# A change to a kernel

A Trainium2 kernel in raw Bass. Each change is traced through the code before it is run; then its result is given, and at the end why.

## The inputs

From the reference program:

~~~python
kernel_name = 'mk_lm_tower_d1_tok_ids1024_r4_3b31d1'
~~~

The reference program's inputs, by name, type and shape:

~~~text
x: int32 [8, 512]
L0_tok_W: float32 [50257, 256]
L0_attn_WQ_w: float32 [256, 256]
L0_attn_WQ_b: float32 [256]
L0_attn_WK_w: float32 [256, 256]
L0_attn_WK_b: float32 [256]
L0_attn_WV_w: float32 [256, 256]
L0_attn_WV_b: float32 [256]
L0_attn_Wo_w: float32 [256, 256]
L0_attn_Wo_b: float32 [256]
L0_ffn_router_w: float32 [256, 8]
L0_ffn_w1: float32 [8, 256, 256]
L0_ffn_w2: float32 [8, 256, 256]
L0_ffn_shared_gate_up: float32 [256, 512]
L0_ffn_shared_down: float32 [256, 256]
L0_ffn_shared_gate_w: float32 [256, 1]
~~~

## The kernel

This version passes the check below. Parts that the changes do not touch are left out, as marked.

~~~python
from contextlib import ExitStack
import concourse.bass as bass
from concourse import mybir
F32 = mybir.dt.float32
F32R = mybir.dt.float32r
BF16 = mybir.dt.bfloat16
I32 = mybir.dt.int32
U32 = mybir.dt.uint32
ALU = mybir.AluOpType
ACT = mybir.ActivationFunctionType
AX = mybir.AxisListType
P = 128
NB, T, D = 8, 512, 256
H, DK = 16, 16
E, F = 8, 256
TB, DC = T // P, D // P
HH = 4
HG = H // HH
CH = E + 1
STEPS = 12
LOOP_FIRST = 2
HALF = DK // 2
TERMS_Q = (0, 0, 1, 0, 2, 1)
TERMS_K = (0, 1, 0, 2, 0, 1)
NT = len(TERMS_Q)
KS = NT * DK
KM = KS + 3
LOADS = 2 * NT * 16
EPS = 1e-5
NEG = -3.0e38
SCALE = 1.0 / DK ** 0.5
MAX_FILLS = ((3,), (2,), (0, 1))
NF = HH * len(MAX_FILLS)
ROUND_KEYS = ((0,), (1,), (2, 3))
NR = len(ROUND_KEYS)
MOE_LAST = 4 * CH + 1
def max_fills(i):
    if i >= 8:
        return []
    return [3 * (i // 2) + 2] if i % 2 else [3 * (i // 2), 3 * (i // 2) + 1]
def moe_step(s, i):
    return (-2, STEPS * 3 + i - 3) if s == 0 else (-1, STEPS * (s - 1) + i - 3)
# ... lines 43 to 69 left out
class Round:
    def __init__(self, t, fixed=None):
        self.t = t
        n = t if fixed is None else fixed
        self.n = n
        self.nxt = 0 <= n + 1 < NB
        self.att = 0 <= n < NB
        self.epi = 0 <= n - 1 < NB
        self.tail = 0 <= n - 2 < NB
        self.has = {1: self.nxt, 0: self.att, -1: self.epi, -2: self.tail}
    def count(self, per, d, k):
        if isinstance(self.t, int):
            return min(max((self.t + d) * per + k, 0), NB * per)
        assert (LOOP_FIRST + d) * per + k > 0
        return self.t * per + (d * per + k)
    def held(self, eng, per, d, k):
        value = self.count(per, d, k)
        return value if isinstance(value, int) else eng.snap(eng.to_reg(value))
def lm_block_kernel(nc, x, table, pe, cos, sin2, wqkv, bqkv, wo, bo, wr, w1, w2, wgu, wdn, out, loop):
    ctx = ExitStack()
    with ctx:
        def sb(name, shape, dt=F32):
            return ctx.enter_context(nc.sbuf_tensor(name, shape, dt))
        def bank(name, n=1):
            return ctx.enter_context(nc.psum_tensor(name, [P, n, 512], F32))
        def sem(name):
            return ctx.enter_context(nc.semaphore(name))
        parts_dram = nc.dram_tensor("qk_parts", (3, 4, P, T), BF16, kind="Internal").ap()
        base_dram = nc.dram_tensor("pe_plus_bias", (T, D), F32, kind="Internal").ap()
# ... lines 99 to 126 left out
        x2_h, x2_l = sb("x2_h", [P, DC, T], F32R), sb("x2_l", [P, DC, T], F32R)
        hid = sb("hid", [P, 2, T])
        cb = sb("cb", [P, 2, T])
        parts = sb("parts", [P, 3, 4, 2 * P], BF16)
        q_terms = sb("q_terms", [P, HG, HH, T], BF16)
# ... lines 132 to 180 left out
        s_rt = sem("s_rt"); s_lg = sem("s_lg"); s_ex = sem("s_ex"); s_cw = sem("s_cw"); s_ct = sem("s_ct")
        s_ce = sem("s_ce"); s_sp = sem("s_sp"); s_cb = sem("s_cb")
        s_up = sem("s_up"); s_th = sem("s_th"); s_gx = sem("s_gx"); s_gs = sem("s_gs"); s_g = sem("s_g"); s_gh = sem("s_gh")
        s_gl = sem("s_gl"); s_dn = sem("s_dn")
        s_ye = sem("s_ye"); s_yt = sem("s_yt"); s_fin = sem("s_fin"); s_out = sem("s_out")
        READ = {"plain": (s_mr, HG * NF), "router": (s_lg, 3), "heads": (s_on, HG), "weights": (s_ce, 1),
                "spread": (s_cb, CH), "maxima": (s_me, HG)}
        USES = ring_uses()
        def ring_bank(use):
            return USES.index(use) % 2
# ... lines 191 to 204 left out
        def rounds(eng, body):
            for n in range(-1, LOOP_FIRST):
                body(Round(n))
            if loop:
                with eng.Fori(LOOP_FIRST, NB - 1) as t:
                    body(Round(t, fixed=3))
            else:
                for n in range(2, NB - 1):
                    body(Round(n))
            for n in (NB - 1, NB, NB + 1):
                body(Round(n))
        def seq(ap, r, d):
            if isinstance(r.t, int):
                return ap[r.t + d:r.t + d + 1]
            return ap[bass.ds(r.t + d, 1)]
        def weight_pieces():
            cut = []
            def rows(w):
                return w.rearrange("(c p) n -> p c n", p=P)
# ... lines 224 to 235 left out
        def stage(n, width):
            flat = h1[:].rearrange("p k d -> p (k d)")[:, 512 * (n % 2):512 * (n % 2) + width]
            return flat if width == 512 and weight_shape(n) == 1 else flat.rearrange("p (c n) -> p c n", c=DC)
        def weight_shape(n):
            return 1 if len(weight_pieces()[n][1].shape) == 2 else 2
# ... lines 241 to 286 left out
            def load_terms(r, d, g):
                stored, scored = r.held(sp, 32, d, 32), r.held(sp, HG * STEPS, d - 1, STEPS * (g + 1))
                sp.wait_ge(s_pw, stored)
                sp.wait_ge(s_sf, scored)
                rows = slice((g % 2) * 64, (g % 2) * 64 + 64)
                for j in range(NT):
                    for c, terms, dst in ((0, TERMS_Q, q_terms), (2, TERMS_K, k_terms)):
                        sp.dma_start(dst[DK * j:DK * (j + 1), g, :, :],
                                     parts_dram[terms[j], c + g // 2, rows, :].rearrange("(h i) t -> i h t", i=DK))\
                            .then_inc(s_terms[g], 16)
# ... lines 297 to 299 left out
        def _(pe_eng):
            t_eng = pe_eng
            def product(dst, lh, ll, rh, rl, first, last):
                t_eng.matmul(dst, lh, rh, start=first, stop=False, skip_group_check=True)
                t_eng.matmul(dst, lh, rl, start=False, stop=False, skip_group_check=True)
                return t_eng.matmul(dst, ll, rh, start=False, stop=last, skip_group_check=True)
            def plain_scores(r, d, g, f):
                head = f // len(MAX_FILLS)
                use = ("plain", d, NF * g + f)
                t_eng.wait_ge(s_terms[g], r.count(LOADS, d, LOADS))
                t_eng.wait_ge(*ring_free(r, use))
                off = 0
                for qb in MAX_FILLS[f % len(MAX_FILLS)]:
                    last = t_eng.matmul(ring[:, ring_bank(use), off:off + (qb + 1) * P], q_terms[0:KS, g, head, qb * P:(qb + 1) * P],
                                        k_terms[0:KS, g, head, 0:(qb + 1) * P], start=True, stop=True)
                    off += (qb + 1) * P
                last.then_inc(s_mf, 1)
            def scores(r, g, i):
                t_eng.wait_ge(s_mrow[g], r.count(48, 0, 48))
                t_eng.wait_ge(s_exp, r.count(HG * STEPS, 0, STEPS * g + i))
                off = 0
                for kb in ROUND_KEYS[i // HH]:
                    n = T - kb * P
                    last = t_eng.matmul(bank_s[:, 0, off:off + n], k_terms[0:KM, g, i % HH, kb * P:(kb + 1) * P],
                                        q_terms[0:KM, g, i % HH, kb * P:T], start=True, stop=True)
                    off += n
                last.then_inc(s_sf, 1)
# ... lines 327 to 342 left out
            def turn(dst, src, last_sem):
                for c in range(DC):
                    for k in range(TB):
                        last = t_eng.transpose(dst[:, c, k * P:(k + 1) * P], src[:, k, c * P:(c + 1) * P], ident[:])
                last.then_inc(last_sem, 1)
            def qkv(r, k):
# ... lines 349 to 353 left out
                t_eng.wait_ge(s_h1, r.count(1, -1, 1))
                t_eng.wait_ge(s_gx, r.count(2 * CH, -2, 2 * CH))
                t_eng.wait_ge(s_qk, r.count(n, 1, k))
                t_eng.wait_ge(s_vn, r.count(n, 1, k))
# ... lines 358 to 364 left out
            def turn_qk(r, k):
# ... lines 366 to 374 left out
                for c in range(4):
                    last = t_eng.transpose(bank_y[:, k % 2, c * P:(c + 1) * P], cb[:, 0, c * P:(c + 1) * P], ident[:])
                last.then_inc(s_qt, 1)
            def experts(r, d, m, part):
                c, k = m // 4, m % 4
                half = k // 2
                if part == 0 and m == 2:
                    spread_weights(r, d, 0)
                if k % 2 == 0 and c < CH:
                    i = 2 * c + half
                    if part == 0:
                        free = i if c == 0 or (c == 1 and half == 0) else i - 1
                        t_eng.wait_ge(s_gx, r.count(2 * CH, d, free))
                    if part == 0 and i == 0:
                        t_eng.wait_ge(s_x2h, r.count(2, d, 2))
                        t_eng.wait_ge(s_x2l, r.count(2, d, 2))
                        t_eng.wait_ge(s_qk, r.count(TB, d + 2, TB))
                        t_eng.wait_ge(s_vn, r.count(TB, d + 2, TB))
                        t_eng.wait_ge(s_h1, r.count(1, d, 1))
                        if r.n <= 1:
                            t_eng.wait_ge(s_wl, len(weight_pieces()))
                    cols = slice(half * P, half * P + P)
                    dc = part
                    if c == 0:
                        product(bank_fg[:, 0, :], wgu_h[:, dc, cols], wgu_l[:, dc, cols], x2_h[:, dc, :], x2_l[:, dc, :],
                                dc == 0, dc == DC - 1)
                        up = slice(F + half * P, F + half * P + P)
                        last = product(bank_fg[:, 1, :], wgu_h[:, dc, up], wgu_l[:, dc, up], x2_h[:, dc, :], x2_l[:, dc, :],
                                       dc == 0, dc == DC - 1)
                    else:
                        last = product(bank_fg[:, half, :], w1_h[:, dc, c - 1, cols], w1_l[:, dc, c - 1, cols],
                                       x2_h[:, dc, :], x2_l[:, dc, :], dc == 0, dc == DC - 1)
                    if part == 1:
                        last.then_inc(s_up, 1)
                if k % 2 == 1:
                    cc, half = (c - 1, 1) if k == 1 else (c, 0)
                    if 0 <= cc < CH:
                        i = 2 * cc + half
                        if part == 0:
                            t_eng.wait_ge(s_gl, r.count(2 * CH, d, i + 1))
                        if part == 0 and i == 0:
                            t_eng.wait_ge(s_pr, r.count(TB, d + 2, TB))
                            t_eng.wait_ge(s_ph, r.count(TB, d + 2, TB))
                        dd = part
                        cols = slice(dd * P, dd * P + P)
                        wh, wl = (wdn_h[:, half, cols], wdn_l[:, half, cols]) if cc == 0 else \
                                 (w2_h[:, half, cc - 1, cols], w2_l[:, half, cc - 1, cols])
                        last = product(bank_y[:, dd, :], wh, wl, a_h[:, half, :], a_l[:, half, :], i == 0, i == 2 * CH - 1)
                        if part == 1:
                            last.then_inc(s_dn, 1)
                if part == 1 and k == 3 and c + 1 < CH:
                    spread_weights(r, d, c + 1)
            def spread_weights(r, d, c):
                t_eng.wait_ge(s_ce, r.count(1, d, 1))
                t_eng.wait_ge(*ring_free(r, ("spread", d, c)))
                t_eng.matmul(ring[:, ring_bank(("spread", d, c)), :], spread[:, (c + CH - 1) % CH, :], cw_rows[:], start=True, stop=True)\
                    .then_inc(s_sp, 1)
            def body(r):
                for s in range(4):
                    for i in range(STEPS):
                        d, m = moe_step(s, i)
                        plain_d = 1 if s == 3 else 0
                        fills = max_fills(i) if r.has[plain_d] else []
                        moe = r.has[d] and 0 <= m <= MOE_LAST
                        if len(fills) == 2:
                            plain_scores(r, plain_d, (s + 1) % HG, fills[0])
                        if moe:
                            experts(r, d, m, 0)
                        if i == 0 and r.has[-1 if s == 0 else 0]:
                            probs_v(r, -1 if s == 0 else 0, (s - 1) % HG, 2)
                        if r.att and i in (5, 9):
# ... lines 446 to 450 left out
                        if moe:
                            experts(r, d, m, 1)
                        if len(fills) == 2:
                            plain_scores(r, plain_d, (s + 1) % HG, fills[1])
                        if i == 3 and r.has[-1 if s == 0 else 0]:
                            hd, g = (-1, 3) if s == 0 else (0, s - 1)
                            t_eng.wait_ge(s_oe, r.count(HG, hd, g + 1))
# ... lines 458 to 460 left out
                            last.then_inc(s_ot, 1)
                        if i == 9 and r.has[plain_d]:
                            g = (s + 1) % HG
                            t_eng.wait_ge(s_mc, r.count(4 * HG, plain_d, 4 * g + 4))
# ... lines 465 to 470 left out
                        if s == 0 and i == 5 and r.epi:
                            t_eng.wait_ge(s_on, r.count(HG, -1, HG))
                            t_eng.wait_ge(s_gx, r.count(2 * CH, -2, 2 * CH))
                            t_eng.wait_ge(s_qk, r.count(TB, 0, TB))
                            t_eng.wait_ge(s_vn, r.count(TB, 0, TB))
                            turn(bank_fg, o_tok, s_ott)
                        if s == 0 and i == 6 and r.tail:
                            t_eng.wait_ge(s_ye, r.count(1, -2, 1))
                            for k in range(TB):
                                for dd in range(DC):
                                    off = (k % 2) * D + dd * P
                                    last = t_eng.transpose(bank_y[:, k // 2, off:off + P], hid[:, dd, k * P:(k + 1) * P], ident[:])
                            last.then_inc(s_yt, 1)
                        if s == 0 and i == 7 and r.epi:
# ... lines 485 to 537 left out
        def _(act):
            def split_weight(n):
                _, hi, _, width = weight_pieces()[n]
                if n < FIRST_PIECES:
                    act.wait_ge(s_wd[n % 2], 16 * (n // 2 + 1))
                else:
                    act.wait_ge(s_we[n % 2], 16 * ((n - FIRST_PIECES) // 2 + 1))
                nc.scalar.activation(hi, stage(n, width), ACT.Copy).then_inc(s_wh, 1)
            for n in range(FIRST_PIECES):
                split_weight(n)
            def experts(r, d, m):
                c, k = m // 4, m % 4
                i = 2 * c + k // 2
                if k % 2 == 1 and c < CH:
                    act.wait_ge(s_up, r.count(2 * CH, d, i + 1))
                    act.wait_ge(s_gl, r.count(2 * CH, d, i - 1))
                    if i < 2:
                        act.wait_ge(s_gl, r.count(2 * CH, d - 1, 2 * CH))
                    if i < 2:
                        act.wait_ge(s_rot, r.count(TB, d + 2, TB))
                    if i < 2:
                        act.wait_ge(s_yt, r.count(1, d - 1, 1))
                    nc.scalar.activation(hid[:, k // 2, :], bank_fg[:, 0 if c == 0 else k // 2, :], ACT.Tanh, scale=0.5)\
                        .then_inc(s_th, 1)
            def experts_high(r, d, m):
                c, k = m // 4, m % 4
                cc, half = (c, 0) if k == 2 else (c - 1, 1)
                if k % 2 == 0 and 0 <= cc < CH:
                    i = 2 * cc + half
                    act.wait_ge(s_g, r.count(2 * CH, d, i + 1))
                    act.wait_ge(s_dn, r.count(2 * CH, d, i - 1))
                    if i < 2:
                        act.wait_ge(s_qkv, r.count(TB, d + 2, TB))
                    if i < 2:
                        act.wait_ge(s_op, r.count(1, d, 1))
                    nc.scalar.activation(a_h[:, half, :], hid[:, half, :], ACT.Copy).then_inc(s_gh, 1)
            def weights_out(r, d, c):
                act.wait_ge(s_sp, r.count(CH, d, c + 1))
                if c >= 2:
                    act.wait_ge(s_g, r.count(2 * CH, d, 2 * (c - 1)))
                if c < 2:
                    act.wait_ge(s_qt, r.count(TB, d + 2, TB))
                if c < 2:
                    act.wait_ge(s_pl, r.count(TB, d + 2, TB))
                if c < 2:
                    act.wait_ge(s_g, r.count(2 * CH, d - 1, 2 * CH))
                nc.scalar.activation(cb[:, c % 2, :], ring[:, ring_bank(("spread", d, c)), :], ACT.Copy).then_inc(s_cb, 1)
            def high(src, dst, sem_out):
                for c in range(DC):
                    nc.scalar.activation(dst[:, c, :], src[:, c, :], ACT.Copy).then_inc(sem_out, 1)
            def body(r):
                for s in range(4):
                    for i in range(STEPS):
                        d, m = moe_step(s, i)
                        moe = r.has[d] and 0 <= m <= MOE_LAST
                        if moe:
                            experts(r, d, m)
                            if m == 2:
                                weights_out(r, d, 0)
                            experts_high(r, d, m)
                        if r.att:
                            buf, rd = (probs1 if i // HH == 1 else probs0), i // HH
                            g3 = NR * s
                            free = {0: g3, 1: g3 - 1, 2: g3 + 1}[rd]
                            act.wait_ge(s_sf, r.count(HG * STEPS, 0, STEPS * s + i + 1))
                            act.wait_ge(s_pv, r.count(HG * NR, 0, free))
                            n = T if rd == 0 else 3 * P
                            nc.scalar.activation(buf[:, i % HH, 0:n], bank_s[:, 0, 0:n], ACT.Exp, scale=SCALE).then_inc(s_exp, 1)
                        if moe and m % 4 == 3 and m // 4 + 1 < CH:
                            weights_out(r, d, m // 4 + 1)
                        hd, hg = (-1, 3) if s == 0 else (0, s - 1)
                        if i == 0 and r.has[hd]:
                            act.wait_ge(s_pv, r.count(HG * NR, hd, NR * (hg + 1)))
                            act.wait_ge(s_ot, r.count(HG, hd, hg))
                            nc.scalar.activation(heads_t[:], bank_o[:, 0, :], ACT.Copy).then_inc(s_oe, 1)
                        pd = 1 if s == 3 else 0
                        if i == 9 and r.has[pd]:
                            g = (s + 1) % HG
                            act.wait_ge(s_mt, r.count(HG, pd, g + 1))
                            act.wait_ge(s_mrow[(g - 1) % HG], r.count(48, pd - (g == 0), 48))
                            turned = ring[:, ring_bank(("maxima", pd, g)), :].bitcast(BF16)
                            nc.scalar.activation(max_rows[:], turned[0:3 * HH, 0:T], ACT.Copy).then_inc(s_me, 1)
                            act.wait_ge(s_me, r.count(HG, pd, g + 1))
                            act.wait_ge(s_sf, r.count(HG * STEPS, pd - 1, STEPS * (g + 1)))
                            for a in range(3):
                                act.dma_start(q_terms[KS + a:KS + a + 1, g, :, :], max_rows[HH * a:HH * (a + 1), :])\
                                    .then_inc(s_mrow[g], 16)
                        if s == 0 and i == 5 and r.tail:
                            act.wait_ge(s_dn, r.count(2 * CH, -2, 2 * CH))
                            for dd in range(DC):
                                y = nc.scalar.activation(hid[:, dd, :], bank_y[:, dd, :], ACT.Copy)
                            y.then_inc(s_ye, 1)
                        if s == 0 and i == 5 and r.epi:
                            act.wait_ge(s_ott, r.count(1, -1, 1))
                            act.wait_ge(s_dn, r.count(2 * CH, -2, 2 * CH))
                            act.wait_ge(s_qkv, r.count(TB, 0, TB))
                            high(bank_fg, a_h, s_oh)
                        if s == 0 and i == 8 and r.nxt:
                            act.wait_ge(s_xt, r.count(1, 1, 1))
                            act.wait_ge(s_op, r.count(1, -1, 1))
                            act.wait_ge(s_qkv, r.count(TB, 0, TB))
                            high(bank_y, a_h, s_xh)
                        if s == 0 and i == 11 and r.epi:
                            act.wait_ge(s_x2t, r.count(1, -1, 1))
                            act.wait_ge(s_up, r.count(2 * CH, -2, 2 * CH))
                            act.wait_ge(s_rt, r.count(1, -2, 1))
                            high(bank_y, x2_h, s_x2h)
                        if s == 1 and i == 2 and r.epi:
                            act.wait_ge(s_lg, r.count(3, -1, 3))
                            act.wait_ge(s_cw, r.count(CW_OPS, -2, CW_OPS))
                            nc.scalar.activation(ex[:], logit[:], ACT.Exp).then_inc(s_ex, 1)
                        if s == 1 and i == 4 and r.epi:
                            act.wait_ge(s_ct, r.count(1, -1, 1))
                            act.wait_ge(s_sp, r.count(CH, -2, CH))
                            turned = ring[:, ring_bank(("weights", -1, 0)), :].bitcast(BF16)
                            nc.scalar.activation(cw_rows[:], turned[:, 0:T], ACT.Copy).then_inc(s_ce, 1)
                        if s == 1 and i < TB and r.nxt:
                            k = i
                            cols = slice((k % 2) * P, (k % 2 + 1) * P)
                            act.wait_ge(s_qt, r.count(TB, 1, k + 1))
                            if k % 2 == 0:
                                act.wait_ge(s_pw, r.count(32, 1, 16 * (k // 2)))
                            nc.scalar.activation(parts[:, 0, :, cols], bank_y[:, k % 2, :].rearrange("p (c t) -> p c t", c=4),
                                                 ACT.Copy).then_inc(s_ph, 1)
                            act.wait_ge(s_pr, r.count(TB, 1, k + 1))
                            nc.scalar.activation(parts[:, 1, :, cols], cb[:, 1, :].rearrange("p (c t) -> p c t", c=4),
                                                 ACT.Copy).then_inc(s_pm, 1)
                        n = FIRST_PIECES + STEPS * (s - 1) + i
                        if r.n == 0 and FIRST_PIECES <= n + 1 < len(weight_pieces()):
                            src, _, _, width = weight_pieces()[n + 1]
                            act.wait_ge(s_wl, n)
                            act.dma_start(stage(n + 1, width), src).then_inc(s_we[(n + 1) % 2], 16)
                        if r.n == 0 and FIRST_PIECES <= n < len(weight_pieces()):
                            split_weight(n)
            act.wait_ge(go, 1)
            rounds(act, body)
        @block.vector
        def _(dve):
            v = nc.vector
            v.memset(causal[:], 0.0).then_inc(s_cv, 1)
            v.memset(v_aug[:], 1.0).then_inc(s_cv, 1)
            v.memset(cw_parts[:], 0.0).then_inc(s_cv, 1)
            v.memset(bank_o[:, 0, :], 0.0).then_inc(s_cv, 1)
            v.memset(k_terms[KS:P, :, :, :].rearrange("p g h t -> p (g h t)"), 1.0).then_inc(s_cv, 1)
            dve.wait_ge(s_cp, 6)
            v.tensor_copy(identb[:], ident[:]).then_inc(s_cv, 1)
            dve.wait_ge(s_cv, 6)
            dve.wait_ge(s_ld, 48)
            v.memset(minus_half[:], -0.5).then_inc(go, 1)
            dve.wait_ge(s_cd, 32)
            v.tensor_tensor(res[:], res[:], v_new[:, 0:1, :].broadcast_to([P, TB, D]), ALU.add).then_inc(s_base, 1)
            def low_weight(n):
                _, hi, lo, width = weight_pieces()[n]
                dve.wait_ge(s_wh, n + 1)
                v.tensor_tensor(lo, stage(n, width), hi.bitcast(F32), ALU.subtract).then_inc(s_wl, 1)
            for n in range(FIRST_PIECES):
                low_weight(n)
            def statistics(r, d, src, chain):
                for k in range(TB):
                    last = v.bn_stats(stats[:, k, :], src[:, k, :])
                last.then_inc(chain, 1)
                summed = r.held(dve, N_OPS, d, 1)
                dve.wait_ge(go, 1)
                dve.wait_ge(chain, summed)
                for k in range(TB):
                    last = v.bn_aggr(mv[:, k, :], stats[:, k, :])
                last.then_inc(chain, 1)
                dve.wait_ge(chain, r.count(N_OPS, d, 2))
                v.tensor_scalar(var_eps[:], mv[:, :, 1], EPS, None, ALU.add).then_inc(chain, 1)
            def normalise(src, chain):
                for k in range(TB):
                    last = v.tensor_scalar(h_in[:, k, :], src[:, k, :], mv[:, k, 0:1], rstd[:, k:k + 1], ALU.subtract, ALU.mult)
                last.then_inc(chain, 1)
            def low(r, d, src, hi, lo, filled, sem_out):
                for c in range(DC):
                    dve.wait_ge(filled, r.count(2, d, c + 1))
                    v.tensor_tensor(lo[:, c, :], src[:, c, :], hi[:, c, :].bitcast(F32), ALU.subtract).then_inc(sem_out, 1)
            def maxima(r, d, g, f):
                filled = r.held(dve, HG * NF, d, NF * g + f + 1)
                dve.wait_ge(go, 1)
                dve.wait_ge(s_mf, filled)
                b, off = ring_bank(("plain", d, NF * g + f)), 0
                for qb in MAX_FILLS[f % len(MAX_FILLS)]:
                    n = (qb + 1) * P
                    last = v.tensor_tensor_reduce(ring[:, b, off:off + n], ring[:, b, off:off + n], causal[:, T - n:T], 1.0, NEG,
                                                  ALU.add, ALU.max, row_max[:, qb, f // len(MAX_FILLS):f // len(MAX_FILLS) + 1])
                    off += n
                last.then_inc(s_mr, 1)
            def experts(r, d, m):
                c, k = m // 4, m % 4
                if k % 2 == 1 and c < CH:
                    half, i = k // 2, 2 * c + k // 2
                    dve.wait_ge(s_th, r.count(2 * CH, d, i + 1))
                    op = v.scalar_tensor_tensor(out=hid[:, half, :], in0=hid[:, half, :], scalar=1.0,
                                                in1=bank_fg[:, 0 if c == 0 else half, :], op0=ALU.add, op1=ALU.mult)
                    if c == 0:
                        op.then_inc(s_gs, 1)
                        dve.wait_ge(s_gs, r.count(2, d, half + 1))
                        op = v.tensor_tensor(hid[:, half, :], hid[:, half, :], bank_fg[:, 1, :], ALU.mult)
                    op.then_inc(s_gx, 1)
                cc, half = (c, 0) if k == 2 else (c - 1, 1)
                if k % 2 == 0 and 0 <= cc < CH:
                    i = 2 * cc + half
                    dve.wait_ge(s_gh, r.count(2 * CH, d, i + 1))
                    v.tensor_tensor(a_l[:, half, :], hid[:, half, :], a_h[:, half, :].bitcast(F32), ALU.subtract).then_inc(s_gl, 1)
            def route(r):
                base = -1
                done = [0]
                def link(op):
                    done[0] += 1
                    op.then_inc(s_cw, 1)
                def linked():
                    dve.wait_ge(s_cw, r.count(CW_OPS, base, done[0]))
                def linked_alone():
                    so_far = r.held(dve, CW_OPS, base, done[0])
                    dve.wait_ge(go, 1)
                    dve.wait_ge(s_cw, so_far)
                lg = ring[:, ring_bank(("router", -1, 0)), 0:TB * (E + 2)].rearrange("p (k e) -> p k e", k=TB)
                dve.wait_ge(s_rt, r.count(1, -1, 1))
                v.tensor_reduce(nmax[:], lg[:, :, 0:E], AX.X, ALU.max).then_inc(s_lg, 1)
                dve.wait_ge(s_lg, r.count(3, -1, 1))
                dve.wait_ge(s_ex, r.count(1, -2, 1))
                v.tensor_tensor(logit[:, :, 0:E], lg[:, :, 0:E], nmax[:, :].unsqueeze(2).broadcast_to([P, TB, E]), ALU.subtract)\
                    .then_inc(s_lg, 1)
                v.tensor_scalar(logit[:, :, E:CH], lg[:, :, E:CH], -1.0, None, ALU.mult).then_inc(s_lg, 1)
                dve.wait_ge(s_ex, r.count(1, -1, 1))
                dve.wait_ge(s_lg, r.count(3, -1, 3))
                link(v.tensor_reduce(esum[:], ex[:, :, 0:E], AX.X, ALU.add))
                linked()
                link(v.reciprocal(erec[:], esum[:]))
                linked()
                link(v.tensor_tensor(pr[:], ex[:, :, 0:E], erec[:, :].unsqueeze(2).broadcast_to([P, TB, E]), ALU.mult))
                linked_alone()
                for k in range(TB):
                    op = v.max(top8[:, k, :], pr[:, k, :])
                link(op)
                linked_alone()
                for k in range(TB):
                    op = v.max_index(top_i[:, k, :], top8[:, k, :], pr[:, k, :])
                link(op)
                linked()
                link(v.tensor_copy(top_f[:], top_i[:, :, 0:2]))
                linked()
                for dst, j in ((pick, 0), (pick2, 1)):
                    link(v.tensor_tensor(dst[:], iota8[:, :].unsqueeze(1).broadcast_to([P, TB, E]),
                                         top_f[:, :, j:j + 1].broadcast_to([P, TB, E]), ALU.is_equal))
                linked()
                link(v.tensor_tensor(pick[:], pick[:], pick2[:], ALU.add))
                linked()
                link(v.scalar_tensor_tensor(out=cw[:, :, 0:E], in0=pick[:], scalar=0.5, in1=pr[:], op0=ALU.mult, op1=ALU.mult))
                link(v.tensor_scalar(den[:], ex[:, :, E], 1.0, None, ALU.add))
                linked()
                link(v.reciprocal(den[:], den[:]))
                linked()
                link(v.tensor_scalar(cw[:, :, E], den[:], 0.5, None, ALU.mult))
                linked()
                dve.wait_ge(s_ct, r.count(1, -2, 1))
                link(v.tensor_copy(cw_parts[:, :, 0:CH], cw[:]))
                linked()
                link(v.tensor_tensor(cw_rest[:], cw[:], cw_parts[:, :, 0:CH], ALU.subtract))
                linked()
                link(v.tensor_copy(cw_parts[:, :, CH:2 * CH], cw_rest[:]))
                linked()
                link(v.tensor_tensor(cw_parts[:, :, 2 * CH:3 * CH], cw_rest[:], cw_parts[:, :, CH:2 * CH], ALU.subtract))
                assert done[0] == CW_OPS
            def body(r):
                for s in range(4):
                    for i in range(STEPS):
                        d, m = moe_step(s, i)
                        pd, pg = (1 if s == 3 else 0), (s + 1) % HG
                        fills = max_fills(i) if r.has[pd] else []
                        if len(fills) == 2:
                            maxima(r, pd, pg, fills[0])
                        if r.has[d] and 0 <= m <= MOE_LAST:
                            experts(r, d, m)
                        if fills:
                            maxima(r, pd, pg, fills[-1])
                        if i == 8 and r.has[pd]:
                            n = 4 * HG
                            dve.wait_ge(s_mr, r.count(HG * NF, pd, NF * (pg + 1)))
                            dve.wait_ge(s_mt, r.count(HG, pd, pg))
                            v.tensor_scalar(max_parts[:, :, 0, :], row_max[:], -1.0, None, ALU.mult).then_inc(s_mc, 1)
                            dve.wait_ge(s_mc, r.count(n, pd, 4 * pg + 1))
                            v.scalar_tensor_tensor(out=max_rest[:], in0=row_max[:], scalar=-1.0, in1=max_parts[:, :, 0, :],
                                                   op0=ALU.mult, op1=ALU.subtract).then_inc(s_mc, 1)
                            dve.wait_ge(s_mc, r.count(n, pd, 4 * pg + 2))
                            v.tensor_copy(max_parts[:, :, 1, :], max_rest[:]).then_inc(s_mc, 1)
                            dve.wait_ge(s_mc, r.count(n, pd, 4 * pg + 3))
                            v.tensor_tensor(max_parts[:, :, 2, :], max_rest[:], max_parts[:, :, 1, :], ALU.subtract).then_inc(s_mc, 1)
                        hd, hg = (-1, 3) if s == 0 else (0, s - 1)
                        if i == 3 and r.has[hd]:
                            ht = ring[:, ring_bank(("heads", hd, hg)), :].rearrange("p (k h w) -> p k h w", k=TB, h=HH)
                            dve.wait_ge(s_ot, r.count(HG, hd, hg + 1))
                            v.reciprocal(rec[:], ht[:, :, :, DK]).then_inc(s_or, 1)
                            dve.wait_ge(s_or, r.count(HG, hd, hg + 1))
                            dve.wait_ge(s_ott, r.count(1, hd, 0))
                            if s == 1:
                                dve.wait_ge(s_out, r.count(16, -2, 16))
                            v.tensor_tensor(o_tok[:, :, hg * HH * DK:(hg + 1) * HH * DK].rearrange("p k (h w) -> p k h w", h=HH),
                                            ht[:, :, :, 0:DK], rec[:].unsqueeze(3).broadcast_to([P, TB, HH, DK]), ALU.mult)\
                                .then_inc(s_on, 1)
                        if s == 0 and i == 4 and r.nxt:
                            dve.wait_ge(s_gat, r.count(64, 1, 64))
                            statistics(r, 1, h_in, s_n1)
                            dve.wait_ge(s_n1p, r.count(1, 1, 1))
                            normalise(h_in, s_n1)
                        if s == 0 and i == 5 and r.epi:
                            low(r, -1, bank_fg, a_h, a_l, s_oh, s_ol)
                        if s == 0 and i == 6 and r.tail:
                            dve.wait_ge(s_yt, r.count(1, -2, 1))
                            dve.wait_ge(s_ott, r.count(1, -1, 1))
                            dve.wait_ge(s_h1, r.count(1, -2, 1))
                            if not r.epi:
                                dve.wait_ge(s_out, r.count(16, -2, 0))
                            for half in range(2):
                                op = v.tensor_tensor(o_tok[:, 2 * half:2 * half + 2, :], bank_y[:, half, :].rearrange("p (k d) -> p k d", k=2),
                                                     h1[:, 2 * half:2 * half + 2, :], ALU.add)
                            op.then_inc(s_fin, 1)
                        if s == 0 and i == 7 and r.epi:
                            dve.wait_ge(s_op, r.count(1, -1, 1))
                            dve.wait_ge(s_gatr, r.count(64, -1, 64))
                            dve.wait_ge(s_fin, r.count(1, -2, 1))
                            if r.n <= 1:
                                dve.wait_ge(s_wl, len(weight_pieces()))
                            for half in range(2):
                                op = v.tensor_tensor(h1[:, 2 * half:2 * half + 2, :], bank_fg[:, half, :].rearrange("p (k d) -> p k d", k=2),
                                                     res[:, 2 * half:2 * half + 2, :], ALU.add)
                            op.then_inc(s_h1, 1)
                        if s == 0 and i == 8 and r.nxt:
                            low(r, 1, bank_y, a_h, a_l, s_xh, s_xl)
                        if s == 0 and i == 8 and r.epi:
                            dve.wait_ge(s_h1, r.count(1, -1, 1))
                            statistics(r, -1, h1, s_n2)
                            dve.wait_ge(s_n2p, r.count(1, -1, 1))
                            dve.wait_ge(s_xt, r.count(1, 1, 1))
                            normalise(h1, s_n2)
                        if s == 0 and i == 11 and r.epi:
                            low(r, -1, bank_y, x2_h, x2_l, s_x2h, s_x2l)
                        if s == 0 and i == 10 and r.nxt:
                            rotate(r, 0)
                        if s == 1 and i < TB and r.nxt:
                            k = i
                            cols = slice((k % 2) * P, (k % 2 + 1) * P)
                            dve.wait_ge(s_ph, r.count(TB, 1, k + 1))
                            dve.wait_ge(s_pl, r.count(TB, 1, k))
                            v.tensor_tensor(cb[:, 1, :].rearrange("p (c t) -> p c t", c=4),
                                            bank_y[:, k % 2, :].rearrange("p (c t) -> p c t", c=4), parts[:, 0, :, cols],
                                            ALU.subtract).then_inc(s_pr, 1)
                            dve.wait_ge(s_pm, r.count(TB, 1, k + 1))
                            dve.wait_ge(s_pr, r.count(TB, 1, k + 1))
                            v.tensor_tensor(parts[:, 2, :, cols], cb[:, 1, :].rearrange("p (c t) -> p c t", c=4),
                                            parts[:, 1, :, cols], ALU.subtract).then_inc(s_pl, 1)
                            if k + 1 < TB:
                                rotate(r, k + 1)
                        if s == 1 and i == 1 and r.epi:
                            route(r)
                        if r.n == 0 and s >= 1:
                            n = FIRST_PIECES + STEPS * (s - 1) + i
                            if n < len(weight_pieces()):
                                low_weight(n)
            def rotate(r, k):
                dve.wait_ge(s_qkv, r.count(TB, 1, k + 1))
                dve.wait_ge(s_yt, r.count(1, -2, 1))
                dve.wait_ge(s_rot, r.count(TB, 1, k))
                dve.wait_ge(s_gl, r.count(2 * CH, -2, 2 * CH))
                v.tensor_tensor(hid[:, 0, :], bank_fg[:, 0, :], bias[:, 0:2 * D], ALU.add).then_inc(s_qk, 1)
                dve.wait_ge(s_v, r.count(1, 1, 0))
                if r.n < 0:
                    dve.wait_ge(s_base, 1)
                v.tensor_tensor(v_new[:, k, :], bank_fg[:, 1, 0:D], bias[:, 2 * D:3 * D], ALU.add).then_inc(s_vn, 1)
                dve.wait_ge(s_qk, r.count(TB, 1, k + 1))
                x = hid[:, 0, :].rearrange("p (h a w) -> p h a w", a=2, w=HALF)
                y = hid[:, 1, :].rearrange("p (h a w) -> p h a w", a=2, w=HALF)
                for a in range(2):
                    sn = sin_sb[:, k:k + 1, a * HALF:(a + 1) * HALF].broadcast_to([P, 2 * H, HALF])
                    op = v.tensor_tensor(y[:, :, a, :], x[:, :, 1 - a, :], sn, ALU.mult)
                op.then_inc(s_rs, 1)
                dve.wait_ge(s_rs, r.count(TB, 1, k + 1))
                dve.wait_ge(s_rc, r.count(TB, 1, k + 1))
                v.tensor_tensor(cb[:, 0, :], cb[:, 0, :], hid[:, 1, :], ALU.add).then_inc(s_rot, 1)
            rounds(dve, body)
        @block.gpsimd
        def _(pool):
            g = nc.gpsimd
            g.memset(ident[:], 0.0).then_inc(s_cq, 1)
            g.memset(spread[:], 0.0).then_inc(s_cq, 1)
            pool.wait_ge(s_cq, 2)
            g.affine_select(out=ident[:], in_=ident[:], compare_op=ALU.not_equal, fill=1.0, base=0,
                            pattern=[[-1, P]], channel_multiplier=1).then_inc(s_cp, 1)
            for a in range(3):
                g.affine_select(out=spread[:], in_=spread[:], compare_op=ALU.not_equal, fill=1.0, base=-CH * a,
                                pattern=[[-1, CH], [0, P]], channel_multiplier=1).then_inc(s_cp, 1)
                pool.wait_ge(s_cp, a + 2)
            g.iota(iota8[:], pattern=[[1, E]], base=0, channel_multiplier=0,
                   allow_small_or_imprecise_dtypes=True).then_inc(s_cp, 1)
            pool.wait_ge(s_cv, 1)
            last = causal[:, T - P:T]
            g.affine_select(out=last, in_=last, compare_op=ALU.is_ge, fill=NEG, base=0,
                            pattern=[[-1, P]], channel_multiplier=1).then_inc(s_cp, 1)
            pool.wait_ge(go, 1)
            def gather(r, d, dst, tab, ids, row_ids, done):
                here = r.held(pool, 16, d, 16)
                pool.wait_ge(go, 1)
                pool.wait_ge(tab, here)
                pool.wait_ge(ids, here)
                for k in range(TB):
                    g.indirect_dma_start(out=dst[:, k, :], out_offset=None, in_=table,
                                         in_offset=bass.IndirectOffsetOnAxis(ap=row_ids[:, k:k + 1], axis=0),
                                         compute_op=ALU.add).then_inc(done, 16)
            def experts(r, d, m):
                c, k = m // 4, m % 4
                if k % 2 == 1 and c < CH:
                    half, i = k // 2, 2 * c + k // 2
                    pool.wait_ge(s_gx, r.count(2 * CH, d, i + 1))
                    pool.wait_ge(s_cb, r.count(CH, d, c + 1))
                    g.tensor_tensor(hid[:, half, :], hid[:, half, :], cb[:, c % 2, :], ALU.mult).then_inc(s_g, 1)
            def power(r, d, chain, pooled):
                pool.wait_ge(chain, r.count(N_OPS, d, 3))
                g.tensor_tensor(rstd[:], var_eps[:], minus_half[:], ALU.pow).then_inc(pooled, 1)
            def body(r):
                for s in range(4):
                    for i in range(STEPS):
                        d, m = moe_step(s, i)
                        if s == 0 and i == 1 and r.att:
                            projected, used = r.held(pool, TB, 0, TB), r.held(pool, HG * NR, 0, 0)
                            pool.wait_ge(go, 1)
                            pool.wait_ge(s_vn, projected)
                            pool.wait_ge(s_pv, used)
                            g.tensor_copy(v_aug[:, :, :, 0:DK], v_new[:].rearrange("p k (h w) -> p k h w", h=H)).then_inc(s_v, 1)
                        if r.has[d] and 0 <= m <= MOE_LAST:
                            experts(r, d, m)
                        if s == 0 and i == 2 and r.nxt:
                            gather(r, 1, h_in, s_tab, s_idx, idx, s_gat)
                        if r.att and i in (3, 7, 11):
                            rd = i // HH
                            written = r.held(pool, HG * STEPS, 0, STEPS * s + i + 1)
                            pool.wait_ge(go, 1)
                            pool.wait_ge(s_exp, written)
                            if rd == 2:
                                blk = probs0[:, :, 0:T].rearrange("p h (a c) -> p h a c", a=2)[:, :, :, 0:P]
                                op = g.affine_select(out=blk, in_=blk, compare_op=ALU.is_ge, fill=0.0, base=0,
                                                     pattern=[[0, HH], [0, 2], [1, P]], channel_multiplier=-1)
                            else:
                                blk = (probs1 if rd else probs0)[:, :, 0:P]
                                op = g.affine_select(out=blk, in_=blk, compare_op=ALU.is_ge, fill=0.0, base=0,
                                                     pattern=[[0, HH], [1, P]], channel_multiplier=-1)
                            op.then_inc(s_mask, 1)
                        if s == 0 and i == 5 and r.nxt:
                            power(r, 1, s_n1, s_n1p)
                        if s == 0 and i == 9 and r.epi:
                            power(r, -1, s_n2, s_n2p)
                        k = {(0, 10): 0, (1, 0): 1, (1, 1): 2, (1, 2): 3}.get((s, i))
                        if k is not None and r.nxt:
                            pool.wait_ge(s_qk, r.count(TB, 1, k + 1))
                            pool.wait_ge(s_qt, r.count(TB, 1, k))
                            pool.wait_ge(s_g, r.count(2 * CH, -2, 2 * CH))
                            g.tensor_tensor(cb[:, 0, :].rearrange("p (h w) -> p h w", w=HALF),
                                            hid[:, 0, :].rearrange("p (h w) -> p h w", w=HALF),
                                            cos_sb[:, k:k + 1, :].broadcast_to([P, 4 * H, HALF]), ALU.mult).then_inc(s_rc, 1)
                        if s == 2 and i == 4 and r.att:
                            gather(r, 0, res, s_tabr, s_idxr, idx_res, s_gatr)
            rounds(pool, body)
N_OPS = 4
CW_OPS = 17
FIRST_PIECES = 5
def tables():
    import numpy as np
    f = np.float32
    pos = np.arange(T, dtype=f)[:, None]
    i = np.arange(D // 2, dtype=f)[None, :]
    ang = (pos / np.power(f(10000.0), f(2.0) * i / f(D))).astype(f)
    pe = np.zeros((T, D), f)
    pe[:, 0::2], pe[:, 1::2] = np.sin(ang), np.cos(ang)
    freq = f(1.0) / np.power(f(10000.0), f(2.0) * np.arange(HALF, dtype=f) / f(DK))
    rot = (pos * freq[None, :]).astype(f)
    return pe, np.cos(rot).astype(f), np.concatenate([-np.sin(rot), np.sin(rot)], 1).astype(f)
def kernel(**inputs):
    import numpy as np
    import concourse.bacc as bacc
    from concourse.bass_utils import run_bass_kernel_spmd as run
    a = {k: np.asarray(v) for k, v in inputs.items()}
    pe, cos, sin2 = tables()
    layout = {
        "x": a["x"].reshape(NB, TB, P).transpose(0, 2, 1),
        "table": a["L0_tok_W"],
        "pe": pe, "cos": cos, "sin2": sin2,
        "wqkv": np.concatenate([a["L0_attn_WQ_w"].T, a["L0_attn_WK_w"].T, a["L0_attn_WV_w"].T], axis=1),
        "bqkv": np.concatenate([a["L0_attn_WQ_b"], a["L0_attn_WK_b"], a["L0_attn_WV_b"]]),
        "wo": a["L0_attn_Wo_w"].T,
        "bo": a["L0_attn_Wo_b"],
        "wr": np.concatenate([a["L0_ffn_router_w"], a["L0_ffn_shared_gate_w"], np.zeros((D, 1), np.float32)], axis=1),
        "w1": a["L0_ffn_w1"], "w2": a["L0_ffn_w2"],
        "wgu": a["L0_ffn_shared_gate_up"], "wdn": a["L0_ffn_shared_down"],
    }
    nc = bacc.Bacc("TRN2", target_bir_lowering=False, num_devices=1)
    arrays, args = {}, []
    for name, value in layout.items():
        value = np.ascontiguousarray(value)
        arrays["in_" + name] = value
        args.append(nc.dram_tensor("in_" + name, value.shape, mybir.dt.from_np(value.dtype), kind="ExternalInput").ap())
    out = nc.dram_tensor("out_0", (NB, T, D), F32, kind="ExternalOutput").ap()
    lm_block_kernel(nc, *args, out, loop=LOOP)
    r = run(nc, [arrays], core_ids=[0])
    return r.results[0]["out_0"]
LOOP = True
~~~

## The check

Each version is built for the chip and then run in the instruction-level simulator with its race detector on. The run must end, and the outputs must be finite and agree with the reference within bounds. A version can fail by a data race, a semaphore race, a deadlock, NaN or inf, wrong values, a read of memory that it has not written, or a refusal by the build. The simulator fills memory that was never written with NaN and refuses most reads of bytes that still belong to an earlier tile.

## Change 1, to the kernel above

~~~diff
--- before.py
+++ after.py
@@ -735,11 +735,19 @@
                         dve.wait_ge(s_gs, r.count(2, d, half + 1))
                         op = v.tensor_tensor(hid[:, half, :], hid[:, half, :], bank_fg[:, 1, :], ALU.mult)
                     op.then_inc(s_gx, 1)
+                    if i > 0:
+                        weigh(r, d, i)
+                if m == 2:
+                    weigh(r, d, 0)
                 cc, half = (c, 0) if k == 2 else (c - 1, 1)
                 if k % 2 == 0 and 0 <= cc < CH:
                     i = 2 * cc + half
                     dve.wait_ge(s_gh, r.count(2 * CH, d, i + 1))
                     v.tensor_tensor(a_l[:, half, :], hid[:, half, :], a_h[:, half, :].bitcast(F32), ALU.subtract).then_inc(s_gl, 1)
+            def weigh(r, d, i):
+                dve.wait_ge(s_gx, r.count(2 * CH, d, i + 1))
+                dve.wait_ge(s_cb, r.count(CH, d, i // 2 + 1))
+                v.tensor_tensor(hid[:, i % 2, :], hid[:, i % 2, :], cb[:, i // 2 % 2, :], ALU.mult).then_inc(s_g, 1)
             def route(r):
                 base = -1
                 done = [0]
@@ -944,13 +952,6 @@
                     g.indirect_dma_start(out=dst[:, k, :], out_offset=None, in_=table,
                                          in_offset=bass.IndirectOffsetOnAxis(ap=row_ids[:, k:k + 1], axis=0),
                                          compute_op=ALU.add).then_inc(done, 16)
-            def experts(r, d, m):
-                c, k = m // 4, m % 4
-                if k % 2 == 1 and c < CH:
-                    half, i = k // 2, 2 * c + k // 2
-                    pool.wait_ge(s_gx, r.count(2 * CH, d, i + 1))
-                    pool.wait_ge(s_cb, r.count(CH, d, c + 1))
-                    g.tensor_tensor(hid[:, half, :], hid[:, half, :], cb[:, c % 2, :], ALU.mult).then_inc(s_g, 1)
             def power(r, d, chain, pooled):
                 pool.wait_ge(chain, r.count(N_OPS, d, 3))
                 g.tensor_tensor(rstd[:], var_eps[:], minus_half[:], ALU.pow).then_inc(pooled, 1)
@@ -964,8 +965,6 @@
                             pool.wait_ge(s_vn, projected)
                             pool.wait_ge(s_pv, used)
                             g.tensor_copy(v_aug[:, :, :, 0:DK], v_new[:].rearrange("p k (h w) -> p k h w", h=H)).then_inc(s_v, 1)
-                        if r.has[d] and 0 <= m <= MOE_LAST:
-                            experts(r, d, m)
                         if s == 0 and i == 2 and r.nxt:
                             gather(r, 1, h_in, s_tab, s_idx, idx, s_gat)
                         if r.att and i in (3, 7, 11):
~~~

### Trace

1. The diff, in order.
 - Hunk 1, Vector `experts`: after `op.then_inc(s_gx, 1)`, for i > 0 it calls `weigh(r, d, i)`; at m == 2 it calls `weigh(r, d, 0)`. The new `weigh` waits s_gx and s_cb, multiplies `hid[:, i % 2, :]` by `cb[:, i // 2 % 2, :]` and increments s_g.
 - Hunk 2, Pool: `experts` (waits s_gx, s_cb; multiply; s_g) is removed.
 - Hunk 3, Pool `body`: its call is removed.

2. Count of s_g. i runs 0..2*CH-1 = 0..17. The k odd branch with c < 9 gives i = 2c + k//2: m=1 gives i=0, m=3 gives i=1, m=5 gives i=2, up to m=35 giving i=17. `weigh` runs for i=1..17 there, and for i=0 at m=2. That is 18 increments per sequence, as before, and in order 0,1,2,...

3. Name and variable checks. `if i > 0` sits inside the k odd branch, after `half, i` are assigned. `if m == 2` is outside it and uses no i. `weigh` is defined at the same level before `body` runs. Operands are SBUF F32, three [128, 512] regions, all at partition 0, so a Vector multiply is legal, with no quadrant mismatch.

4. Deadlock: i=0. Does s_cb reach 1 without Vector passing m=2? ScalarE at m=2 runs `weights_out(r, d, 0)` before `experts_high(r, d, 2)`. `weights_out` waits s_sp >= 1, s_qt, s_pl and the previous sequence's s_g of 18. TensorE issues `spread_weights(r, d, 0)` at part 0 of m=2, waiting s_ce and ring_free. s_ce comes from ScalarE at s=1, i=4 with d=-1; moe_step(1, i) gives m = i-3, so m=2 is i=5, after it.

5. The step mapping matters: s=1, i=3 is m=0, i=4 m=1, i=5 m=2. Vector's order at step i=5 of s=1: max_fills(5) = [8], one fill, so `experts` precedes `maxima(8)`. At i=4: fills [6,7], `maxima(6)`, `experts(1)`, `maxima(7)`. Thus before weigh(0), Vector has done fills through 7 of group 2.

 Does spread 0 need fill 8's maximum? The ring has two banks, alternating by use order, in ring_uses, which is left out. ring_free probably waits the reader of the use two before. TensorE at i=5: fills has one entry, so no plain_scores before or after by the visible `if len(fills) == 2` lines; the single fill must sit in left-out lines 446 to 450 or thereabouts. In TensorE's body, `experts(r, d, m, 0)` comes first, issuing spread 0 at m=2, before the odd step's fill. Its prior uses are then fills 6, 7 and possibly weights. fill 7's plain_scores is at i=4 after experts part 1, so spread follows it, and bank reuse needs at most fill 6 read, which Vector did in i=4. If the order in the ring needed fill 7, that too is done. So spread 0 closes on Vector's side.

6. The later spreads: `spread_weights(r, d, c + 1)` at part 1, k == 3, m = 4c+3. Vector needs s_cb >= c+1 first for i=2c at m=4c+1, two steps later. m=3 is i=6 of s=1: TensorE plain_scores(fills[0]=9), experts part 0, experts part 1 including spread 1, then fill 10. Spread 1 may need fills 8 or 9 read; Vector at i=6 does `maxima(9)` first, then experts(3). Vector experts(3): waits s_th >= 2, weigh(1) waits s_cb >= 1. No need of spread 1. At m=5 (i=8) weigh(2) needs s_cb >= 2; ScalarE's `weights_out(1)` at m=3 waits only s_sp 2, as c=1 < 2.

7. ScalarE `weights_out(c >= 2)` waits s_g >= 2(c-1): for c=2 at m=7, s_g >= 2, done by weigh(1) at m=3. For c=8 at m=31, s_g >= 14, i=13 at m=27. Fine; cb[c % 2] readers two chunks back are complete.

8. Does a chain pass through ScalarE in-order steps? Vector m=2: weigh(0), then waits s_gh >= 1. ScalarE `experts_high(m=2)` waits s_g >= 1. Previously Pool supplied s_g; now Vector supplies it just before its s_gh wait. Then m=4: cc=0, half=1, i=1: s_gh >= 2 needs s_g >= 2, from weigh(1) at m=3. m=6: i=2, s_g >= 3 from weigh(2) at m=5. The last, m=36: cc=8, i=17, weigh(17) at m=35. All earlier in Vector's queue.

 m=1 differs: weigh(0) at m=1 would wait for s_cb, which ScalarE sends at m=2. Does ScalarE at m=1 need something of Vector's after that? The postponement avoids the matter. At m=2, ScalarE before `weights_out(0)`: its step i=4 exp waits s_sf, TensorE in order.

9. Could TensorE stall before spread 0 on Vector work queued after weigh(0)? TensorE at s=1,i=4 and before: `scores`, and qkv/turn_qk for i < TB=4; what these need of Vector is queued before s=1, i=4. `weights_out(0)` waits s_qt >= TB and s_pl >= TB: s_pl's last is Vector s=1, i=3, before. s_ct is TensorE's, following Vector's `route` at s=1,i=1, before i=5. The "weights" reader s_ce at ScalarE i=4. ScalarE steps i=4 and i=5 wait s_up, s_gl counts at most i-1: for m=1, s_gl of d-1 total, done by Vector earlier. s_pv for exp, where TensorE's probs_v needs Pool's mask. Pool has fewer waits now. Closes.

 For mid chunks: ScalarE m=3 `experts` waits s_gl >= 0 (i-1=0) and m=5 (i=2) waits s_gl >= 1, from Vector m=2. TensorE m=3 part 0 waits s_gl >= 1. Vector m=2 supplies it. No cycle.

10. Chunk c's spread against the ring with Vector's order at m=4c+3, with a group boundary. m=7 is s=1,i=10: fills empty. At that step ring uses include maxima at i=9 (read by ScalarE). s_mt needs s_mc from Vector i=8, after experts(5) there. weigh(2) at i=8 needs s_cb 2, sent by ScalarE at i=6 (m=3), needing spread 1 at TensorE i=6, whose prior uses are fills ≤ 9 in issue order, read by Vector by i=6 before experts. Holds. m=11 is s=2,i=2: fills [3,4]; spread follows fill 3, weigh(6) at m=13, i=4 comes later. m=15 is i=6 and m=19 is i=10, the same pattern. d=-2 wrap in s=0: m=33+i; m=35 at i=2, no spread after c=8 (m=31 is s=3,i=10).

11. Races on hid. Next readers and writers: `experts` ScalarE Tanh into hid[k//2] waits s_gl >= i-1, after the subtract for i-2, which follows s_gh, which follows s_g. The Vector subtract reads hid after weigh, through s_gh, waited by ScalarE on s_g: transitive completion. weigh waits s_gx i+1, so the same-queue read-after-write of hid is covered; the Trainium skill's Vector page names a semaphore as one cure for a same-engine read-after-write. The c == 0 case also increments s_gx after the second multiply.

12. Semaphore races: s_gx was counted by Vector only, still. s_g moves from Pool to Vector entirely. Waits on s_g at ScalarE and Pool (`pool.wait_ge(s_g, 2*CH)` before the cos product) still cover cb readers. Removed Pool waits: s_gx and s_cb. Did Pool rely on them? Its `cb[:, 0, :]` write waits s_qk, s_qt, s_g; reader Vector weigh reports through s_g, and ScalarE's cb write precedes weigh by s_cb, so the write is ordered. `hid[:, 0, :]` read waits s_qk. Vector's cb[:, 1, :] write at s=1 waits s_ph, after `rotate`, which waits s_gl for d=-2; weigh is on the same engine and its completion precedes s_gl.

13. Loop-held waits. Passing code uses `held` plus `dve.wait_ge(go, 1)` in places where a wait would carry a register expression with an instruction such as the max operations; the new waits use plain r.count, like `dve.wait_ge(s_th, r.count(...))` before scalar_tensor_tensor, then an s_gs wait and a tensor_tensor. weigh puts two register waits before one tensor_tensor, as `s_ph` and `s_pl` do before theirs. In the unrolled rounds values are integers; in the loop count asserts (2-2)*18+i+1 > 0, and for s_cb 0+1 > 0. Both hold.

14. Pool's emptied steps: Pool's gather at s=0,i=2 waits s_tab, s_idx; h_in reuse was not visibly protected by s_gx or s_cb, though the loads' waits are in left-out lines. gather into res at s=2,i=4 waits s_tabr, whose producer must be ordered after Vector's res read. v_aug copy at s=0,i=1 waits s_vn and s_pv. Masks wait s_exp, which includes s_pv for the buffer. power writes rstd: waits chain 3 of this round; the last reader of rstd, `normalise`, precedes statistics on Vector, and N_OPS=4 with chain n1 vs n2 interleave: power for n2 waits s_n2 3, whose increments follow normalise n1 in Vector queue.

15. The riskiest new access is weigh's wait on s_cb inside Vector's queue, which could close a cycle through the ring; the call at m == 2, after the fills 6 and 7 maxima, breaks it. The ring's exact rule is unseen. Forecast: a pass.

Verdict before the run: it passes the check (chance of passing: 80 in 100).

### Result

The version passed the check.

## Why change 1 passed

A near version deadlocked:

~~~text
DeadlockException: Deadlock detected!
simulate(): machine quiescent with 21 timeline(s) still parked — deadlock:
  Core 0: ACT waits for PE, PE waits for DVE, DVE waits for ACT.
  The program has branches, so an instruction said to be still to come may never run.
  Core 0: ACT is stuck at I-5083 (EventSemaphore, just before kernel.py:584): s_sp (Sem175) is 0 and must be >= 1. PE I-1593 (Matmult, kernel.py:430) would add 1, but PE is stuck at it; 35
~~~

From that version to this one:

~~~diff
--- before.py
+++ after.py
@@ -736,7 +736,8 @@
                         op = v.tensor_tensor(hid[:, half, :], hid[:, half, :], bank_fg[:, 1, :], ALU.mult)
                     op.then_inc(s_gx, 1)
-                    dve.wait_ge(s_gx, r.count(2 * CH, d, i + 1))
-                    dve.wait_ge(s_cb, r.count(CH, d, c + 1))
-                    v.tensor_tensor(hid[:, half, :], hid[:, half, :], cb[:, c % 2, :], ALU.mult).then_inc(s_g, 1)
+                    if i > 0:
+                        weigh(r, d, i)
+                if m == 2:
+                    weigh(r, d, 0)
                 cc, half = (c, 0) if k == 2 else (c - 1, 1)
                 if k % 2 == 0 and 0 <= cc < CH:
@@ -744,4 +745,8 @@
                     dve.wait_ge(s_gh, r.count(2 * CH, d, i + 1))
                     v.tensor_tensor(a_l[:, half, :], hid[:, half, :], a_h[:, half, :].bitcast(F32), ALU.subtract).then_inc(s_gl, 1)
+            def weigh(r, d, i):
+                dve.wait_ge(s_gx, r.count(2 * CH, d, i + 1))
+                dve.wait_ge(s_cb, r.count(CH, d, i // 2 + 1))
+                v.tensor_tensor(hid[:, i % 2, :], hid[:, i % 2, :], cb[:, i // 2 % 2, :], ALU.mult).then_inc(s_g, 1)
             def route(r):
                 base = -1
~~~

The riskiest place is the new wait on s_cb inside Vector's own queue. In the near version chunk 0's half 0 was weighed inline at m = 1, which is s = 1, i = 4. There `max_fills(4)` is [6, 7], and Vector runs `maxima(r, pd, pg, fills[0])`, then `experts(r, d, m)`, then `maxima(r, pd, pg, fills[-1])`. So it waited for s_cb before reading fill 7.

The message shows the ring of waits: ACT needs s_sp >= 1, PE's matmul that would add it is stuck, PE waits for DVE, DVE for ACT. That matmul is the spread matmul. `ring_free` is not printed, so the awaited read is deduced. Among the plain reads (s_mr), fill 6 was done before the experts at i = 4. Fill 8 comes after `weigh(r, d, 0)` in the version that passed. The router and heads reads come earlier. That leaves fill 7.

The line that keeps this right is `if m == 2:` with `weigh(r, d, 0)`: m = 2 falls at i = 5, after the fill 7 maximum. The later halves can stay inline, because spread c + 1 is issued at m = 4c + 3 and its first weighing is at m = 4c + 5. ScalarE's `experts_high` wants s_g >= 1 only at m = 2, after its `weights_out(r, d, 0)`, and Vector weighs before its s_gh wait. The rule is queue order, from the code and the message.

The trace in hindsight. Step 15, resting on steps 5 and 8, decided it: moving half 0's weighing past the fill 6 and 7 maxima breaks the ring of waits. Step 5 is false where it says "bank reuse needs at most fill 6 read": fill 6 was already read before the blocked wait in the near version, so the spread needs fill 7. Step 5's fallback, that fill 7 is done too, is what carries the conclusion. Step 6 is false where it says `weights_out(1)` "waits only s_sp 2, as c=1 < 2": for c < 2 the code also waits s_qt, s_pl and the previous sequence's s_g. Those counts were already reached for `weights_out(r, d, 0)`, so nothing changes. Steps 5, 6 and 10 rested on the unprinted `ring_free` and `ring_uses`, and step 5 also guessed where the odd step's fill is issued. The result settles the doubt about a ring cycle for this order in the simulator; chip timing is not run. Step 14 left the loads' waits open, and the passed check found no race there.

To carry over. When work that waits on another engine moves into an in-order queue, check whether the signal it awaits depends on a later instruction of that same queue, here a ring-bank read placed after the new wait.
